# A change to a kernel

A Trainium2 kernel in raw Bass. Each change is traced through the code before it is run; then its result is given, and at the end why.

## The inputs

From the reference program:

~~~python
kernel_name = 'mk_gnn_resnorm_d1_gnn_r8_7c8440'
~~~

The reference program's inputs, by name, type and shape:

~~~text
x: float32 [6250, 128]
src: int32 [200000]
dst: int32 [200000]
edge_attr_256: float32 [200000, 256]
L0_gnn_W1_w: float32 [128, 256]
L0_gnn_W1_b: float32 [128]
L0_gnn_W2_w: float32 [128, 128]
L0_gnn_W2_b: float32 [128]
L0_gnn_W3_w: float32 [128, 128]
L0_gnn_W3_b: float32 [128]
L0_gnn_ln1_g: float32 [128]
L0_gnn_ln1_b: float32 [128]
L0_gnn_d1_w: float32 [512, 128]
L0_gnn_d1_b: float32 [512]
L0_gnn_d2_w: float32 [128, 512]
L0_gnn_d2_b: float32 [128]
L0_gnn_ln2_g: float32 [128]
L0_gnn_ln2_b: float32 [128]
~~~

## The kernel

This version passes the check below.

~~~python
from contextlib import ExitStack
import concourse.bass as bass
from concourse import mybir
ALU = mybir.AluOpType
ACT = mybir.ActivationFunctionType
F32 = mybir.dt.float32
F32R = mybir.dt.float32r
BF16 = mybir.dt.bfloat16
I32 = mybir.dt.int32
P = 128
H = 128
K_IN = 256
KC = K_IN // P
FF = 512
FC = FF // P
NODES = 6250
EDGES = 200000
SCALE = 30.0
EPS = 1e-5
TPB = 4
BLOCK = TPB * P
UNROLL = 4
BLOCKS = -(-EDGES // BLOCK)
TILES = -(-EDGES // P)
PADDED_EDGES = BLOCKS * BLOCK
GROUPS = -(-NODES // (TPB * P))
CPP = GROUPS * TPB
PADDED_NODES = P * CPP
TRASH = PADDED_NODES
ZERO_ROWS = 27
RPP = -(-(CPP + 1) // ZERO_ROWS) * ZERO_ROWS
ROWS = P * RPP
DIV_SHIFT = 14
DIV_MUL = -(-(1 << DIV_SHIFT) // (CPP // 4))
assert CPP % 4 == 0 and all((n // 4 * DIV_MUL) >> DIV_SHIFT == n // CPP for n in range(PADDED_NODES))
assert PADDED_NODES // 4 * DIV_MUL < 1 << 24
FIRST_IDS = 8
TABLES = TPB
WHOLE = 2
PIECE_ROWS = 9
PIECES_AFTER = {2: 2, 3: 2, 4: 2, 5: 2, 6: 2, 7: 2}
FIRST_TABLES = (0, 1) * 4 + (0, 1, 2) * 4 + (0, 1, 2, 3)
NORM3 = 1
NORM2 = 2
PROJECT = 2
FEED = 3
HN = 4
NORM1 = 5
LAYER3 = 6
TURN = 7
TABLES_AHEAD = 8
NORM_LEADS = (NORM1, NORM2, NORM3)
WEIGHT_COLS = {"w1": KC * H, "b1": 1, "w2": H, "w3": H, "d1": FF, "d1b": FC, "d2": FC * H}
ROW_NAMES = ("b3", "g1", "be1", "d2b", "g2", "be2")
class Step:
    def __init__(self, base, n, unroll):
        self.base, self.n, self.unroll = base, n, unroll
        self.slot = n % unroll
    def ahead(self, k):
        return Step(self.base, self.n + k, self.unroll)
    def number(self):
        return self.n if self.base is None else self.base * self.unroll + self.n
    def exists(self, count):
        return self.base is not None or 0 <= self.n < count
def steps(eng, count, unroll, lead, whole=None):
    turns = ((count if whole is None else whole) - lead) // unroll
    loop = turns > 2
    for n in range(-lead, unroll if loop else count):
        yield Step(None, n, unroll)
    if loop:
        with eng.Fori(1, turns) as turn:
            for slot in range(unroll):
                yield Step(turn, slot, unroll)
        for n in range(turns * unroll, count):
            yield Step(None, n, unroll)
def after(eng, sems, step, inc=1, upto=None):
    back = inc - (inc if upto is None else upto)
    if step.base is None:
        if step.n >= 0:
            eng.wait_ge(sems[step.slot], (step.n // step.unroll + 1) * inc - back)
    else:
        assert (step.n // step.unroll + 2) * inc > back
        eng.wait_ge(sems[step.slot], step.base * inc + ((step.n // step.unroll + 1) * inc - back))
def apart(eng):
    eng.nop(nofuse=True)
def build(nc, edges_t, src_cols, x, weights, rows, b2_in, out):
    with ExitStack() as ctx:
        def sb(name, shape, dt=F32):
            return ctx.enter_context(nc.sbuf_tensor(name, shape, dt))
        def ps(name, shape):
            return ctx.enter_context(nc.psum_tensor(name, shape, F32))
        def sem(name):
            return ctx.enter_context(nc.semaphore(name))
        def sems(name, n):
            return [sem(f"{name}{k}") for k in range(n)]
        tables = [nc.dram_tensor(f"node_sums{t}", (ROWS, H), F32, kind="Internal").ap() for t in range(TABLES)]
        rows_ps = ps("rows_ps", [P, TPB, P])
        h1_ps = [ps(f"h1_ps{k}", [P, BLOCK]) for k in range(2)]
        h2_ps = [ps(f"h2_ps{k}", [P, TPB, H]) for k in range(2)]
        sum_ps = [ps(f"sum_ps{k}", [P, TPB, H]) for k in range(2)]
        count_ps = ps("count_ps", [P, CPP])
        ident = sb("ident", [P, P])
        not_before = sb("not_before", [P, P])
        iota_i = sb("iota_i", [P, P], I32)
        iota = sb("iota", [P, P], BF16)
        trash_i = sb("trash_i", [P, 1], I32)
        trash = sb("trash", [P, 1])
        ones3 = sb("ones3", [3, P], BF16)
        zero_h = sb("zero_h", [P, P], BF16)
        x_sb = sb("x_sb", [P, CPP, H])
        zeros = x_sb[:, 0:ZERO_ROWS, :]
        weights_sb = sb("weights_sb", [P, sum(WEIGHT_COLS.values())])
        at, part = 0, {}
        for name, width in WEIGHT_COLS.items():
            part[name] = weights_sb[:, at:at + width]
            at += width
        w1_sb = part["w1"].rearrange("p (k f) -> p k f", k=KC)
        w2_sb, w3_sb, d1_sb, b1_sb, d1b_sb = (part[name] for name in ("w2", "w3", "d1", "b1", "d1b"))
        d2_sb = part["d2"].rearrange("p (c f) -> p c f", c=FC)
        b2_row = sb("b2_row", [3, H])
        b2_rest = sb("b2_rest", [3, 2, H])
        b2_part = sb("b2_part", [3, 3, H], BF16)
        b2_sum = sb("b2_sum", [3, 2, H])
        b2_split = sb("b2_split", [3, H], BF16)
        bcast = sb("bcast", [P, len(ROW_NAMES), H])
        B3, G1, BE1, D2B, G2, BE2 = (bcast[:, k, :] for k in range(len(ROW_NAMES)))
        be1_d2b = sb("be1_d2b", [P, H])
        src_sb = sb("src_sb", [P, BLOCKS, TPB], I32)
        ids = sb("ids", [P, BLOCKS, 3, TPB])
        edge_in = [sb(f"edge_in{k}", [P, KC, BLOCK]) for k in range(UNROLL)]
        ids_now = [sb(f"ids_now{k}", [P, 3, TPB]) for k in range(UNROLL)]
        same = [sb(f"same{k}", [P, TPB, P], F32R) for k in range(UNROLL)]
        rank = [sb(f"rank{k}", [P, TPB]) for k in range(UNROLL)]
        dest_f = [sb(f"dest_f{k}", [P, TPB]) for k in range(UNROLL)]
        dest = [sb(f"dest{k}", [P, TPB], I32) for k in range(UNROLL)]
        hot_p = [sb(f"hot_p{k}", [P, TPB, P], BF16) for k in range(UNROLL)]
        hot_c = [sb(f"hot_c{k}", [P, TPB, CPP], BF16) for k in range(UNROLL)]
        h1 = [sb(f"h1_{k}", [P, BLOCK]) for k in range(2)]
        h2_hi = [sb(f"h2_hi{k}", [P, TPB, H], F32R) for k in range(2)]
        h2_lo = [sb(f"h2_lo{k}", [P, TPB, H], F32R) for k in range(2)]
        sums = [sb(f"sums{k}", [P, TPB, H]) for k in range(UNROLL)]
        tab_in = [sb(f"tab_in{k}", [P, TABLES, TPB, H]) for k in range(2)]
        pair_sum = sb("pair_sum", [P, TABLES // 2, TPB, H])
        agg, hn, hn_t = sums[0:2], sums[2:4], h1
        agg_t = [sb(f"agg_t{k}", [P, BLOCK]) for k in range(2)]
        count_sb = sb("count_sb", [P, CPP])
        xb = sb("xb", [P, CPP, H])
        dh_x = sb("dh_x", [P, TPB, H])
        count_now = sb("count_now", [P, TPB])
        y = [[sb(f"y{k}_{q}", [P, TPB, H]) for q in range(2)] for k in range(3)]
        scaled1 = [sb(f"scaled1_{k}", [P, TPB, H]) for k in range(2)]
        scaled2 = sb("scaled2", [P, TPB, H])
        hb = [sb(f"hb{k}", [P, TPB, H]) for k in range(2)]
        hid = [[edge_in[2 * k + c // KC][:, c % KC, :] for c in range(FC)] for k in range(2)]
        normed = [[sb(f"normed{k}_{q}", [P, TPB, H]) for q in range(2)] for k in range(3)]
        stats = [sb(f"stats{k}", [P, TPB, 6]) for k in range(3)]
        mean_var = [sb(f"mean_var{k}", [P, 3, TPB, 2]) for k in range(2)]
        std = [sb(f"std{k}", [P, 3, TPB]) for k in range(2)]
        rstd = [sb(f"rstd{k}", [P, 3, TPB]) for k in range(2)]
        shift = [sb(f"shift{k}", [P, 3, TPB]) for k in range(2)]
        eps = sb("eps", [P, 1])
        weights_in = sem("weights_in")
        rows_in = sem("rows_in")
        src_in = sems("src_in", 2)
        consts_made = sem("consts_made")
        dve_step = sem("dve_step")
        zeros_made = sem("zeros_made")
        eps_made = sem("eps_made")
        pool_step = sem("pool_step")
        tables_zeroed = sems("tables_zeroed", TABLES)
        pe_const = sem("pe_const")
        edges_in = sems("edges_in", UNROLL)
        ids_ready = sems("ids_ready", UNROLL)
        rows_ready = sems("rows_ready", UNROLL)
        h1_done = sems("h1_done", UNROLL)
        h1_ready = sems("h1_ready", UNROLL)
        h2_done = sems("h2_done", UNROLL)
        h2_hi_ready = sems("h2_hi_ready", UNROLL)
        h2_ready = sems("h2_ready", UNROLL)
        rank_made = sems("rank_made", UNROLL)
        dest_f_made = sems("dest_f_made", UNROLL)
        rows_chosen = sems("rows_chosen", UNROLL)
        sum_done = sems("sum_done", UNROLL)
        sums_ready = sems("sums_ready", UNROLL)
        scattered = [sems(f"scattered{t}_", UNROLL) for t in range(TPB)]
        edges_done = sem("edges_done")
        counts_done = sem("counts_done")
        counts_ready = sem("counts_ready")
        x_all_in = sem("x_all_in")
        tables_in = sems("tables_in", 2)
        pairs_added = sems("pairs_added", 2)
        agg_ready = sems("agg_ready", 2)
        agg_turned = sems("agg_turned", 2)
        agg_t_ready = sems("agg_t_ready", 2)
        dh_done = sems("dh_done", 2)
        dh_x_made = sems("dh_x_made", 2)
        y_made = [sems(f"y{k}_made", 2) for k in range(3)]
        stats_made = [sems(f"stats_made{k}_", 2) for k in range(3)]
        var_ready = [sems(f"var_ready{k}_", 2) for k in range(3)]
        std_ready = sems("std_ready", 2)
        rstd_made = sems("rstd_made", 2)
        shift_ready = sems("shift_ready", 2)
        normed_ready = [sems(f"normed_ready{k}_", 2) for k in range(3)]
        scaled1_made = sems("scaled1_made", 2)
        scaled2_made = sems("scaled2_made", 2)
        hn_ready = sems("hn_ready", 2)
        hb_ready = sems("hb_ready", 2)
        xb_ready = sem("xb_ready")
        row_made = sem("row_made")
        hn_turned = sems("hn_turned", 2)
        hn_t_ready = sems("hn_t_ready", 2)
        hid_done = sems("hid_done", 2)
        hid_ready = sems("hid_ready", 2)
        ff_done = sems("ff_done", 2)
        stored = sems("stored", 2)
        WEIGHTS = 2
        ZERO_DMAS = [RPP // (ZERO_ROWS if t < WHOLE else PIECE_ROWS) for t in range(TABLES)]
        X_GROUPS = 2
        X_DMAS = -(-GROUPS // X_GROUPS)
        PE_CONSTS = 3
        block = ctx.enter_context(nc.Block())
        @block.sync
        def _(sp):
            sp.dma_start(src_sb[:, 0:FIRST_IDS], src_cols[:, 0:FIRST_IDS]).then_inc(src_in[0], 16)
            sp.dma_start(weights_sb[:], weights).then_inc(weights_in, 16)
            sp.dma_start(b2_row[:], b2_in.to_broadcast([3, H])).then_inc(weights_in, 16)
            def load(s):
                after(sp, h1_done, s.ahead(-UNROLL))
                sp.dma_start(edge_in[s.slot][:], edges_t[s.number()]).then_inc(edges_in[s.slot], 16)
            def zero(t, first, count):
                sp.dma_start(tables[t].rearrange("(p r) f -> p r f", p=P)[:, first:first + count],
                             zeros[:, 0:count]).then_inc(tables_zeroed[t], 16)
            pieces = [(t, first) for t in range(WHOLE, TABLES) for first in range(0, RPP, PIECE_ROWS)]
            def load_first(n):
                load(Step(None, n, UNROLL))
                for t, first in [pieces.pop(0) for _ in range(PIECES_AFTER.get(n, 0))]:
                    zero(t, first, PIECE_ROWS)
            load_first(0)
            load_first(1)
            sp.wait_ge(zeros_made, 2)
            for t in range(WHOLE):
                for first in range(0, RPP, ZERO_ROWS):
                    zero(t, first, ZERO_ROWS)
            for n in range(2, UNROLL):
                load_first(n)
            sp.dma_start(src_sb[:, FIRST_IDS:], src_cols[:, FIRST_IDS:]).then_inc(src_in[1], 16)
            sp.dma_start(bcast[:], rows.to_broadcast([P, len(ROW_NAMES) * H]).rearrange(
                "p (k f) -> p k f", f=H)).then_inc(rows_in, 16)
            def load_x(first, count):
                first, end = first * TPB, min(first + count, GROUPS) * TPB
                sp.dma_start(x_sb[:, first:end, :], x.rearrange("(p c) f -> p c f", p=P)[:, first:end]
                             ).then_inc(x_all_in, 16)
            groups_of_x = 0
            for s in steps(sp, BLOCKS, UNROLL, UNROLL, TILES // TPB):
                if s.ahead(UNROLL).exists(BLOCKS):
                    if s.base is not None:
                        load(s.ahead(UNROLL))
                    elif s.n >= 0:
                        load_first(s.n + UNROLL)
                if s.base is None and s.n > BLOCKS - 2 * UNROLL:
                    if groups_of_x == 0:
                        for t in range(TABLES):
                            sp.wait_ge(tables_zeroed[t], 16 * ZERO_DMAS[t])
                    after(sp, h1_done, s)
                    load_x(groups_of_x, X_GROUPS)
                    groups_of_x += X_GROUPS
            while groups_of_x < X_DMAS * X_GROUPS:
                load_x(groups_of_x, X_GROUPS)
                groups_of_x += X_GROUPS
            def nodes(ap, g):
                return ap.rearrange("(p g c) f -> g p c f", g=GROUPS, c=TPB)[g]
            def load_tables(s):
                after(sp, agg_ready, s.ahead(-2))
                for t in range(TABLES):
                    sp.dma_start(tab_in[s.slot][:, t], nodes(tables[t][0:PADDED_NODES], s.number())
                                 ).then_inc(tables_in[s.slot], 16)
            def store(s):
                after(sp, normed_ready[2], s)
                sp.dma_start(nodes(out, s.number()), normed[2][s.slot][:]).then_inc(stored[s.slot], 16)
            sp.wait_ge(edges_done, 1)
            for s in steps(sp, GROUPS, 2, TABLES_AHEAD + 1):
                if s.ahead(TABLES_AHEAD + 1).exists(GROUPS):
                    load_tables(s.ahead(TABLES_AHEAD + 1))
                if s.exists(GROUPS):
                    store(s)
            for q in range(2):
                sp.wait_ge(stored[q], 16 * ((GROUPS + 1 - q) // 2))
        @block.gpsimd
        def _(pool):
            nc.gpsimd.memset(zeros[:, ZERO_ROWS // 2:], 0.0).then_inc(zeros_made, 1)
            nc.gpsimd.memset(ident[:], 0.0).then_inc(pool_step, 1)
            nc.gpsimd.memset(not_before[:], 1.0).then_inc(pool_step, 1)
            pool.wait_ge(pool_step, 2)
            nc.gpsimd.affine_select(out=ident[:], in_=ident[:], compare_op=ALU.not_equal, fill=1.0, base=0,
                                    pattern=[[-1, P]], channel_multiplier=1).then_inc(consts_made, 1)
            nc.gpsimd.affine_select(out=not_before[:], in_=not_before[:], compare_op=ALU.is_ge, fill=0.0, base=0,
                                    pattern=[[-1, P]], channel_multiplier=1).then_inc(consts_made, 1)
            nc.gpsimd.iota(iota_i[:], [[1, P]], base=0, channel_multiplier=0).then_inc(consts_made, 1)
            nc.gpsimd.iota(trash_i[:], [[0, 1]], base=TRASH, channel_multiplier=1).then_inc(consts_made, 1)
            def table_of(tile):
                return FIRST_TABLES[tile] if tile < len(FIRST_TABLES) else tile % TPB
            def wait_for_table(tile):
                before = [i for i in range(tile) if table_of(i) == table_of(tile)]
                if before:
                    after(pool, scattered[before[-1] % TPB], Step(None, before[-1] // TPB, UNROLL), 16)
                else:
                    pool.wait_ge(tables_zeroed[table_of(tile)], 16 * ZERO_DMAS[table_of(tile)])
            def scatter(s):
                after(pool, sums_ready, s)
                after(pool, rows_chosen, s)
                for t in range(TPB if s.base is not None else min(TPB, TILES - s.n * TPB)):
                    if s.base is None:
                        wait_for_table(s.n * TPB + t)
                    else:
                        after(pool, scattered[t], s.ahead(-1), 16)
                    table = tables[t if s.base is not None else table_of(s.n * TPB + t)]
                    apart(pool)
                    pool.indirect_dma_start(
                        table, bass.IndirectOffsetOnAxis(ap=dest[s.slot][:, t:t + 1], axis=0),
                        sums[s.slot][:, t, :], None, compute_op=ALU.add).then_inc(scattered[t][s.slot], 16)
            assert len(FIRST_TABLES) <= (2 * UNROLL - 1) * TPB
            for s in steps(pool, BLOCKS, UNROLL, UNROLL, TILES // TPB):
                if s.ahead(UNROLL).exists(BLOCKS):
                    scatter(s.ahead(UNROLL))
            for t in range(TPB):
                for k in range(UNROLL):
                    pool.wait_ge(scattered[t][k], 16 * len(range(k * TPB + t, TILES, UNROLL * TPB)))
            pool.sem_inc(edges_done, 1)
            def add_tables(s):
                q = s.slot
                after(pool, tables_in, s, 16 * TABLES)
                after(pool, agg_turned, s.ahead(-2))
                after(pool, agg_ready, s.ahead(-1))
                for k in range(TABLES // 2):
                    nc.gpsimd.tensor_tensor(pair_sum[:, k], tab_in[q][:, 2 * k], tab_in[q][:, 2 * k + 1],
                                            ALU.add).then_inc(pairs_added[q], 1)
                after(pool, pairs_added, s, TABLES // 2)
                nc.gpsimd.tensor_tensor(agg[q][:], pair_sum[:, 0], pair_sum[:, 1], ALU.add).then_inc(agg_ready[q], 1)
            def add_d2b(s):
                after(pool, scaled1_made, s)
                after(pool, y_made[1], s.ahead(-2))
                nc.gpsimd.tensor_tensor(hb[s.slot][:], scaled1[s.slot][:], be1_d2b[:].unsqueeze(1).to_broadcast([P, TPB, H]),
                                        ALU.add).then_inc(hb_ready[s.slot], 1)
            def third_input(s):
                q = s.slot
                after(pool, normed_ready[1], s)
                after(pool, y_made[2], s.ahead(-1))
                nc.gpsimd.tensor_tensor(scaled2[:], normed[1][q][:], G2.unsqueeze(1).to_broadcast([P, TPB, H]),
                                        ALU.mult).then_inc(scaled2_made[q], 1)
                after(pool, scaled2_made, s)
                after(pool, normed_ready[2], s.ahead(-2))
                apart(pool)
                nc.gpsimd.tensor_tensor(y[2][q][:], scaled2[:], xb[:, bass.ds(s.number() * TPB, TPB), :],
                                        ALU.add).then_inc(y_made[2][q], 1)
            pool.wait_ge(row_made, 1)
            pool.wait_ge(xb_ready, 1)
            for s in steps(pool, GROUPS, 2, TABLES_AHEAD):
                if s.ahead(NORM3).exists(GROUPS):
                    third_input(s.ahead(NORM3))
                if s.ahead(HN).exists(GROUPS):
                    add_d2b(s.ahead(HN))
                if s.ahead(TABLES_AHEAD).exists(GROUPS):
                    add_tables(s.ahead(TABLES_AHEAD))
        @block.scalar
        def _(act):
            def relu1(s):
                after(act, h1_done, s)
                after(act, h2_done, s.ahead(-2))
                nc.scalar.activation(h1[s.slot % 2][:], h1_ps[s.slot % 2][:], ACT.Relu,
                                     bias=b1_sb[:, 0:1]).then_inc(h1_ready[s.slot], 1)
            def relu2(s):
                after(act, h2_done, s)
                after(act, sum_done, s.ahead(-2))
                nc.scalar.activation(h2_hi[s.slot % 2][:], h2_ps[s.slot % 2][:], ACT.Relu).then_inc(h2_hi_ready[s.slot], 1)
            def take_sums(s):
                after(act, sum_done, s)
                for t in range(TPB):
                    after(act, scattered[t], s.ahead(-UNROLL), 16)
                nc.scalar.copy(sums[s.slot][:], sum_ps[s.slot % 2][:]).then_inc(sums_ready[s.slot], 1)
            act.wait_ge(weights_in, 16 * WEIGHTS)
            for s in steps(act, BLOCKS, UNROLL, 2, TILES // TPB):
                if s.ahead(2).exists(BLOCKS):
                    relu1(s.ahead(2))
                if s.ahead(1).exists(BLOCKS):
                    relu2(s.ahead(1))
                if s.exists(BLOCKS):
                    take_sums(s)
            act.wait_ge(counts_done, 1)
            nc.scalar.mul(count_sb[:], count_ps[:], 1.0 / SCALE).then_inc(counts_ready, 1)
            def take_agg(s):
                after(act, agg_turned, s)
                after(act, dh_done, s.ahead(-2))
                nc.scalar.copy(agg_t[s.slot][:], rows_ps[:].rearrange("p t n -> p (t n)")).then_inc(agg_t_ready[s.slot], 1)
            def take_hn(s):
                after(act, hn_turned, s)
                after(act, hid_done, s.ahead(-2), FC)
                nc.scalar.copy(hn_t[s.slot][:], sum_ps[0][:].rearrange("p t n -> p (t n)")).then_inc(hn_t_ready[s.slot], 1)
            def take_hidden(s, c):
                after(act, hid_done, s, FC, c + 1)
                after(act, ff_done, s.ahead(-2))
                nc.scalar.activation(hid[s.slot][c], h1_ps[c % 2][:], ACT.Relu,
                                     bias=d1b_sb[:, c:c + 1]).then_inc(hid_ready[s.slot], 1)
            def root(step, norms):
                for k, s in norms:
                    after(act, var_ready[k], s)
                q = step.slot
                after(act, rstd_made, step.ahead(-2))
                nc.scalar.activation(std[q][:], mean_var[q][:, :, :, 1], ACT.Sqrt, bias=eps[:, 0:1]
                                     ).then_inc(std_ready[q], 1)
            def normalize(step, k, s):
                q = step.slot
                after(act, shift_ready, step)
                after(act, [scaled1_made, scaled2_made][k] if k < 2 else stored, s.ahead(-2), 1 if k < 2 else 16)
                for t in range(TPB):
                    op = nc.scalar.activation(normed[k][s.slot][:, t, :], y[k][s.slot][:, t, :], ACT.Identity,
                                              bias=shift[q][:, k, t:t + 1], scale=rstd[q][:, k, t:t + 1])
                op.then_inc(normed_ready[k][s.slot], 1)
            act.wait_ge(eps_made, 3)
            def normalize_all(s, of=range(3)):
                for k in of:
                    if s.ahead(NORM_LEADS[k] - 1).exists(GROUPS):
                        normalize(s.ahead(NORM1 - 1), k, s.ahead(NORM_LEADS[k] - 1))
            for s in steps(act, GROUPS, 2, TURN):
                feeds = s.ahead(FEED).exists(GROUPS)
                if feeds:
                    take_hn(s.ahead(FEED))
                for k in range(3):
                    normalize_all(s, [k])
                    if feeds:
                        take_hidden(s.ahead(FEED), k)
                if feeds:
                    take_hidden(s.ahead(FEED), 3)
                if s.ahead(TURN).exists(GROUPS):
                    take_agg(s.ahead(TURN))
                norms = [(k, s.ahead(lead)) for k, lead in enumerate(NORM_LEADS) if s.ahead(lead).exists(GROUPS)]
                if norms:
                    root(s.ahead(NORM1), norms)
        @block.tensor
        def _(pe):
            pe.wait_ge(consts_made, 4)
            pe.wait_ge(weights_in, 16 * WEIGHTS)
            pe.wait_ge(pe_const, PE_CONSTS)
            nc.tensor.matmul(count_ps[:], zero_h[:], zero_h[:, 0:CPP], start=True, stop=False)
            def spread_ids(s):
                after(pe, ids_ready, s)
                after(pe, rank_made, s.ahead(-1))
                for t in range(TPB):
                    mm = nc.tensor.transpose(rows_ps[:, t, :], ids_now[s.slot][:, 0, t:t + 1].to_broadcast([P, P]), ident[:])
                mm.then_inc(rows_ready[s.slot], 1)
            def layer1(s):
                after(pe, edges_in, s, 16)
                after(pe, h1_ready, s.ahead(-2))
                for k in range(KC):
                    mm = nc.tensor.matmul(h1_ps[s.slot % 2][:], w1_sb[:, k, :], edge_in[s.slot][:, k, :],
                                          start=(k == 0), stop=(k == KC - 1))
                mm.then_inc(h1_done[s.slot], 1)
            def layer2(s):
                after(pe, h1_ready, s)
                after(pe, h2_ready, s.ahead(-2))
                h2o = h2_ps[s.slot % 2]
                nc.tensor.matmul(h2o[:], ones3[:], b2_split[:].unsqueeze(1).to_broadcast([3, TPB, H]),
                                 start=True, stop=False)
                for t in range(TPB):
                    mm = nc.tensor.matmul(h2o[:, t, :], h1[s.slot % 2][:, t * P:(t + 1) * P], w2_sb[:],
                                          start=False, stop=(t == TPB - 1))
                mm.then_inc(h2_done[s.slot], 1)
            def sum_same(s):
                after(pe, rank_made, s)
                after(pe, h2_ready, s)
                after(pe, sums_ready, s.ahead(-2))
                for t in range(TPB):
                    for part in (h2_hi, h2_lo):
                        nc.tensor.matmul(sum_ps[s.slot % 2][:, t, :], same[s.slot][:, t, :], part[s.slot % 2][:, t, :],
                                         start=(part is h2_hi), stop=(part is h2_lo))
                after(pe, rows_chosen, s)
                for t in range(TPB):
                    mm = nc.tensor.matmul(count_ps[:], hot_p[s.slot][:, t, :], hot_c[s.slot][:, t, :],
                                          start=False, stop=False)
                mm.then_inc(sum_done[s.slot], 1)
            for s in steps(pe, BLOCKS, UNROLL, 2, TILES // TPB):
                if s.ahead(2).exists(BLOCKS):
                    spread_ids(s.ahead(2))
                    layer1(s.ahead(2))
                if s.ahead(1).exists(BLOCKS):
                    layer2(s.ahead(1))
                if s.exists(BLOCKS):
                    sum_same(s)
            nc.tensor.matmul(count_ps[:], zero_h[:], zero_h[:, 0:CPP], start=False, stop=True).then_inc(counts_done, 1)
            last = Step(None, BLOCKS - 1, UNROLL)
            after(pe, rank_made, last)
            after(pe, h2_ready, last)
            after(pe, sums_ready, last)
            after(pe, sums_ready, last.ahead(-1))
            def turn_agg(s):
                after(pe, agg_ready, s)
                after(pe, agg_t_ready, s.ahead(-1))
                for t in range(TPB):
                    mm = nc.tensor.transpose(rows_ps[:, t, :], agg[s.slot][:, t, :], ident[:])
                mm.then_inc(agg_turned[s.slot], 1)
            def layer3(s):
                after(pe, agg_t_ready, s)
                after(pe, dh_x_made, s.ahead(-1))
                for t in range(TPB):
                    mm = nc.tensor.matmul(h2_ps[0][:, t, :], agg_t[s.slot][:, t * P:(t + 1) * P], w3_sb[:],
                                          start=True, stop=True)
                mm.then_inc(dh_done[s.slot], 1)
            def turn_hn(s):
                after(pe, hn_ready, s)
                after(pe, hn_t_ready, s.ahead(-1))
                for t in range(TPB):
                    mm = nc.tensor.transpose(sum_ps[0][:, t, :], hn[s.slot][:, t, :], ident[:])
                mm.then_inc(hn_turned[s.slot], 1)
            def hidden(s, c):
                if c == 0:
                    after(pe, hn_t_ready, s)
                if c < 2:
                    after(pe, hid_ready, s.ahead(-1), FC, c + 3)
                else:
                    after(pe, hid_ready, s, FC, c - 1)
                nc.tensor.matmul(h1_ps[c % 2][:], d1_sb[:, c * P:(c + 1) * P], hn_t[s.slot][:],
                                 start=True, stop=True).then_inc(hid_done[s.slot], 1)
            def project(s, t):
                if t == 0:
                    after(pe, y_made[1], s.ahead(-1))
                    after(pe, hid_ready, s, FC)
                for c in range(FC):
                    mm = nc.tensor.matmul(h2_ps[1][:, t, :], hid[s.slot][c][:, t * P:(t + 1) * P], d2_sb[:, c, :],
                                          start=(c == 0), stop=(c == FC - 1))
                if t == TPB - 1:
                    mm.then_inc(ff_done[s.slot], 1)
            for s in steps(pe, GROUPS, 2, TURN):
                if s.ahead(FEED).exists(GROUPS):
                    turn_hn(s.ahead(FEED))
                for k in range(TPB):
                    if s.ahead(FEED).exists(GROUPS):
                        hidden(s.ahead(FEED), k)
                    if s.ahead(PROJECT).exists(GROUPS):
                        project(s.ahead(PROJECT), k)
                if s.ahead(LAYER3).exists(GROUPS):
                    layer3(s.ahead(LAYER3))
                if s.ahead(TURN).exists(GROUPS):
                    turn_agg(s.ahead(TURN))
        @block.vector
        def _(dve):
            half = ZERO_ROWS // 2
            nc.vector.memset(zeros[:, 0:half], 0.0).then_inc(zeros_made, 1)
            nc.vector.memset(eps[:], EPS).then_inc(eps_made, 1)
            for q in range(2):
                nc.vector.memset(mean_var[q][:], 1.0).then_inc(eps_made, 1)
            nc.vector.memset(zero_h[:], 0.0).then_inc(pe_const, 1)
            nc.vector.memset(ones3[:], 1.0).then_inc(pe_const, 1)
            done = [0]
            def then(instruction):
                done[0] += 1
                instruction.then_inc(dve_step, 1)
                dve.wait_ge(dve_step, done[0])
            def work_out_ids(a, b):
                node, part, col = (ids[:, a:b, k, :] for k in range(3))
                div = src_sb[:, a:b]
                then(nc.vector.tensor_copy(node, div))
                then(nc.vector.tensor_scalar(div, div, 2, None, ALU.logical_shift_right))
                then(nc.vector.tensor_scalar(div, div, DIV_MUL, None, ALU.mult))
                then(nc.vector.tensor_scalar(div, div, DIV_SHIFT, None, ALU.logical_shift_right))
                then(nc.vector.tensor_copy(part, div))
                then(nc.vector.scalar_tensor_tensor(out=col, in0=part, scalar=-float(CPP), in1=node,
                                                    op0=ALU.mult, op1=ALU.add))
            dve.wait_ge(src_in[0], 16)
            work_out_ids(0, FIRST_IDS)
            dve.wait_ge(consts_made, 4)
            then(nc.vector.tensor_copy(iota[:], iota_i[:]))
            then(nc.vector.tensor_copy(trash[:], trash_i[:]))
            dve.wait_ge(weights_in, 16 * WEIGHTS)
            then(nc.vector.tensor_copy(b2_part[:, 0], b2_row[:]))
            then(nc.vector.tensor_tensor(b2_rest[:, 0], b2_row[:], b2_part[:, 0], ALU.subtract))
            then(nc.vector.tensor_copy(b2_part[:, 1], b2_rest[:, 0]))
            then(nc.vector.tensor_tensor(b2_rest[:, 1], b2_rest[:, 0], b2_part[:, 1], ALU.subtract))
            then(nc.vector.tensor_copy(b2_part[:, 2], b2_rest[:, 1]))
            then(nc.vector.tensor_scalar(b2_sum[:, 0], b2_part[:, 0], ident[0:3, 0:1], None, ALU.mult))
            then(nc.vector.scalar_tensor_tensor(out=b2_sum[:, 1], in0=b2_part[:, 1], scalar=ident[0:3, 1:2],
                                                in1=b2_sum[:, 0], op0=ALU.mult, op1=ALU.add))
            nc.vector.scalar_tensor_tensor(out=b2_split[:], in0=b2_part[:, 2], scalar=ident[0:3, 2:3],
                                           in1=b2_sum[:, 1], op0=ALU.mult, op1=ALU.add).then_inc(pe_const, 1)
            def take_ids(s):
                after(dve, rows_ready, s.ahead(-UNROLL))
                after(dve, rows_chosen, s.ahead(-UNROLL))
                nc.vector.tensor_copy(ids_now[s.slot][:], ids[:, s.number()]).then_inc(ids_ready[s.slot], 1)
            def compare(s):
                k = s.slot
                after(dve, rows_ready, s)
                after(dve, ids_ready, s)
                after(dve, sum_done, s.ahead(-UNROLL))
                for t in range(TPB):
                    op = nc.vector.scalar_tensor_tensor(
                        out=same[k][:, t, :], in0=rows_ps[:, t, :], scalar=ids_now[k][:, 0, t:t + 1],
                        in1=not_before[:], op0=ALU.is_equal, op1=ALU.mult, accum_out=rank[k][:, t:t + 1])
                op.then_inc(rank_made[k], 1)
            def choose_rows(s):
                k = s.slot
                for t in range(TPB):
                    after(dve, scattered[t], s.ahead(-UNROLL), 16)
                after(dve, rank_made, s)
                nc.vector.tensor_scalar(dest_f[k][:], rank[k][:], 1.5, trash[:, 0:1],
                                        ALU.is_gt, ALU.mult).then_inc(dest_f_made[k], 1)
                after(dve, dest_f_made, s)
                nc.vector.tensor_tensor(dest[k][:], dest_f[k][:], ids_now[k][:, 0, :], ALU.max).then_inc(rows_chosen[k], 1)
            def one_hot(s):
                k = s.slot
                for t in range(TPB):
                    nc.vector.tensor_scalar(hot_p[k][:, t, :], iota[:], ids_now[k][:, 1, t:t + 1], None, ALU.is_equal)
                    nc.vector.tensor_scalar(hot_c[k][:, t, :], iota[:, 0:CPP], ids_now[k][:, 2, t:t + 1],
                                                 None, ALU.is_equal)
            def low_part(s):
                after(dve, h2_hi_ready, s)
                after(dve, sum_done, s.ahead(-2))
                nc.vector.scalar_tensor_tensor(out=h2_lo[s.slot % 2][:], in0=h2_ps[s.slot % 2][:], scalar=0.0,
                                               in1=h2_hi[s.slot % 2][:].bitcast(F32), op0=ALU.max,
                                               op1=ALU.subtract).then_inc(h2_ready[s.slot], 1)
            for s in steps(dve, BLOCKS, UNROLL, 3, TILES // TPB):
                if s.ahead(3).exists(BLOCKS):
                    take_ids(s.ahead(3))
                if s.ahead(2).exists(BLOCKS):
                    compare(s.ahead(2))
                if s.base is None and s.n == UNROLL - 1:
                    dve.wait_ge(src_in[1], 16)
                    work_out_ids(FIRST_IDS, BLOCKS)
                    dve.wait_ge(rows_in, 16)
                    nc.vector.tensor_tensor(be1_d2b[:], BE1, D2B, ALU.add).then_inc(row_made, 1)
                if s.ahead(1).exists(BLOCKS):
                    low_part(s.ahead(1))
                if s.ahead(2).exists(BLOCKS):
                    one_hot(s.ahead(2))
                    choose_rows(s.ahead(2))
            dve.wait_ge(x_all_in, 16 * X_DMAS)
            nc.vector.tensor_tensor(xb[:], x_sb[:], BE2.unsqueeze(1).to_broadcast([P, CPP, H]), ALU.add).then_inc(xb_ready, 1)
            def row_over(ap):
                return ap.unsqueeze(1).to_broadcast([P, TPB, H])
            def statistics(k, s):
                after(dve, y_made[k], s)
                after(dve, var_ready[k], s.ahead(-1))
                for t in range(TPB):
                    op = nc.vector.bn_stats(stats[k][:, t, :], y[k][s.slot][:, t, :])
                op.then_inc(stats_made[k][s.slot], 1)
            def variance(step, k, s):
                q = step.slot
                after(dve, stats_made[k], s)
                after(dve, shift_ready, step.ahead(-2))
                apart(dve)
                for t in range(TPB):
                    op = nc.vector.bn_aggr(mean_var[q][:, k, t, :], stats[k][:, t, :])
                op.then_inc(var_ready[k][s.slot], 1)
            def first_input(s):
                q, c = s.slot, s.number() * TPB
                after(dve, dh_done, s)
                after(dve, y_made[0], s.ahead(-1))
                nc.vector.tensor_copy(count_now[:], count_sb[:, bass.ds(c, TPB)])
                nc.vector.scalar_tensor_tensor(out=dh_x[:], in0=h2_ps[0][:], scalar=1.0 / SCALE,
                                               in1=x_sb[:, bass.ds(c, TPB), :], op0=ALU.mult,
                                               op1=ALU.add).then_inc(dh_x_made[q], 1)
                after(dve, dh_x_made, s)
                after(dve, normed_ready[0], s.ahead(-2))
                for t in range(TPB):
                    op = nc.vector.scalar_tensor_tensor(out=y[0][q][:, t, :], in0=B3, scalar=count_now[:, t:t + 1],
                                                        in1=dh_x[:, t, :], op0=ALU.mult, op1=ALU.add)
                op.then_inc(y_made[0][q], 1)
            def scale_first(s):
                after(dve, normed_ready[0], s)
                after(dve, hn_ready, s.ahead(-2))
                after(dve, hb_ready, s.ahead(-2))
                nc.vector.tensor_tensor(scaled1[s.slot][:], normed[0][s.slot][:], row_over(G1),
                                        ALU.mult).then_inc(scaled1_made[s.slot], 1)
            def shift_first(s):
                after(dve, scaled1_made, s)
                after(dve, hn_turned, s.ahead(-2))
                nc.vector.tensor_tensor(hn[s.slot][:], scaled1[s.slot][:], row_over(BE1),
                                        ALU.add).then_inc(hn_ready[s.slot], 1)
            def second_input(s):
                q = s.slot
                after(dve, ff_done, s)
                after(dve, hb_ready, s)
                after(dve, normed_ready[1], s.ahead(-2))
                nc.vector.tensor_tensor(y[1][q][:], h2_ps[1][:], hb[q][:], ALU.add).then_inc(y_made[1][q], 1)
            def reciprocals(step, s):
                q = step.slot
                after(dve, std_ready, step)
                for k, lead in enumerate(NORM_LEADS):
                    if s.ahead(lead - 2).exists(GROUPS):
                        after(dve, normed_ready[k], s.ahead(lead - 2))
                nc.vector.reciprocal(rstd[q][:], std[q][:]).then_inc(rstd_made[q], 1)
                after(dve, rstd_made, step)
                nc.vector.scalar_tensor_tensor(out=shift[q][:], in0=mean_var[q][:, :, :, 0], scalar=-1.0, in1=rstd[q][:],
                                               op0=ALU.mult, op1=ALU.mult).then_inc(shift_ready[q], 1)
            dve.wait_ge(counts_ready, 1)
            for s in steps(dve, GROUPS, 2, NORM1):
                step = s.ahead(NORM1)
                first, second, third, scales = (s.ahead(lead) for lead in (NORM1, NORM2, NORM3, HN))
                if first.exists(GROUPS):
                    first_input(first)
                    statistics(0, first)
                if scales.exists(GROUPS):
                    scale_first(scales)
                if first.exists(GROUPS):
                    variance(step, 0, first)
                if scales.exists(GROUPS):
                    shift_first(scales)
                if third.exists(GROUPS):
                    statistics(2, third)
                if second.exists(GROUPS):
                    second_input(second)
                if third.exists(GROUPS):
                    variance(step, 2, third)
                if second.exists(GROUPS):
                    statistics(1, second)
                    variance(step, 1, second)
                if first.exists(GROUPS) or third.exists(GROUPS):
                    reciprocals(step, s)
def kernel(x, src, dst, edge_attr_256, L0_gnn_W1_w, L0_gnn_W1_b, L0_gnn_W2_w, L0_gnn_W2_b, L0_gnn_W3_w,
           L0_gnn_W3_b, L0_gnn_ln1_g, L0_gnn_ln1_b, L0_gnn_d1_w, L0_gnn_d1_b, L0_gnn_d2_w, L0_gnn_d2_b,
           L0_gnn_ln2_g, L0_gnn_ln2_b):
    import numpy as np
    import concourse.bacc as bacc
    from concourse.bass_utils import run_bass_kernel_spmd
    def chunks(a):
        t = np.asarray(a).T
        return t.reshape(-1, P, t.shape[1]).transpose(1, 0, 2).reshape(P, -1)
    def row(a):
        return np.asarray(a).reshape(1, -1)
    def column(a, n=P):
        return np.ascontiguousarray(np.asarray(a).reshape(-1, n).T)
    edge_pad = PADDED_EDGES - EDGES
    edges = np.pad(np.asarray(edge_attr_256), ((0, edge_pad), (0, 0)))
    edges_t = np.ascontiguousarray(edges.reshape(BLOCKS, BLOCK, KC, P).transpose(0, 3, 2, 1))
    src_cols = column(np.pad(np.asarray(src), (0, edge_pad), constant_values=NODES)).reshape(P, BLOCKS, TPB)
    by_partition = {
        "w1": chunks(L0_gnn_W1_w), "b1": column(L0_gnn_W1_b), "w2": chunks(L0_gnn_W2_w),
        "w3": chunks(L0_gnn_W3_w), "d1": chunks(L0_gnn_d1_w), "d1b": column(L0_gnn_d1_b),
        "d2": chunks(L0_gnn_d2_w),
    }
    arrays = {
        "edges_t": edges_t,
        "src_cols": src_cols,
        "x": np.pad(np.asarray(x), ((0, PADDED_NODES - NODES), (0, 0))),
        "weights": np.concatenate([by_partition[name] for name in WEIGHT_COLS], axis=1),
        "rows": np.concatenate([row(a) for a in (L0_gnn_W3_b, L0_gnn_ln1_g, L0_gnn_ln1_b, L0_gnn_d2_b,
                                                 L0_gnn_ln2_g, L0_gnn_ln2_b)], axis=1),
        "b2_in": row(L0_gnn_W2_b),
    }
    nc = bacc.Bacc("TRN2", target_bir_lowering=False, num_devices=1)
    aps = {n: nc.dram_tensor(n, a.shape, mybir.dt.from_np(a.dtype), kind="ExternalInput").ap()
           for n, a in arrays.items()}
    out = nc.dram_tensor("out", (PADDED_NODES, H), F32, kind="ExternalOutput").ap()
    build(nc, out=out, **aps)
    result = run_bass_kernel_spmd(nc, [arrays], core_ids=[0])
    return result.results[0]["out"][:NODES]
~~~

## The check

Each version is built for the chip and then run in the instruction-level simulator with its race detector on. The run must end, and the outputs must be finite and agree with the reference within bounds. A version can fail by a data race, a semaphore race, a deadlock, NaN or inf, wrong values, a read of memory that it has not written, or a refusal by the build. The simulator fills memory that was never written with NaN and refuses most reads of bytes that still belong to an earlier tile. The race detector takes semaphore waits and drains, with what follows from them, as order. Queue order serves between TensorE's matmuls and transposes, except in the row-tile case below; on another engine it does not order a compute instruction's write after an earlier compute instruction's read, whatever the distance. It also counts as data races, when nothing orders them, two engines on one PSUM bank and 32-partition quadrant, reads included; two matmuls from different row tiles of one tiling mode into one bank and quadrant; and two Pool instructions in which different Q7 cores both read or both write the same 16 partitions, the cores being counted from each operand's start partition. A wait on an engine's compute instruction covers its earlier compute instructions. Most reads of SBUF or PSUM bytes last written under another tensor's name are refused, padding included.

## Change 1, to the kernel above

~~~diff
--- before.py
+++ after.py
@@ -38,8 +38,9 @@
 TABLES = TPB
 WHOLE = 2
 PIECE_ROWS = 9
-PIECES_AFTER = {2: 2, 3: 2, 4: 2, 5: 2, 6: 2, 7: 2}
-FIRST_TABLES = (0, 1) * 4 + (0, 1, 2) * 4 + (0, 1, 2, 3)
+PACE = 2
+AHEAD_OF_PIECES = 5
+FIRST_TABLES = (0, 1) * 7 + (2, 0, 1) * 4
 NORM3 = 1
 NORM2 = 2
 PROJECT = 2
@@ -62,13 +63,13 @@
         return self.n if self.base is None else self.base * self.unroll + self.n
     def exists(self, count):
         return self.base is not None or 0 <= self.n < count
-def steps(eng, count, unroll, lead, whole=None):
+def steps(eng, count, unroll, lead, whole=None, first_turn=1):
     turns = ((count if whole is None else whole) - lead) // unroll
-    loop = turns > 2
-    for n in range(-lead, unroll if loop else count):
+    loop = turns > first_turn + 1
+    for n in range(-lead, first_turn * unroll if loop else count):
         yield Step(None, n, unroll)
     if loop:
-        with eng.Fori(1, turns) as turn:
+        with eng.Fori(first_turn, turns) as turn:
             for slot in range(unroll):
                 yield Step(turn, slot, unroll)
         for n in range(turns * unroll, count):
@@ -230,19 +231,25 @@
             def zero(t, first, count):
                 sp.dma_start(tables[t].rearrange("(p r) f -> p r f", p=P)[:, first:first + count],
                              zeros[:, 0:count]).then_inc(tables_zeroed[t], 16)
-            pieces = [(t, first) for t in range(WHOLE, TABLES) for first in range(0, RPP, PIECE_ROWS)]
-            def load_first(n):
-                load(Step(None, n, UNROLL))
-                for t, first in [pieces.pop(0) for _ in range(PIECES_AFTER.get(n, 0))]:
-                    zero(t, first, PIECE_ROWS)
-            load_first(0)
-            load_first(1)
+            load(Step(None, 0, UNROLL))
+            load(Step(None, 1, UNROLL))
             sp.wait_ge(zeros_made, 2)
             for t in range(WHOLE):
                 for first in range(0, RPP, ZERO_ROWS):
                     zero(t, first, ZERO_ROWS)
-            for n in range(2, UNROLL):
-                load_first(n)
+                if t == 0:
+                    load(Step(None, 2, UNROLL))
+            for n in range(3, AHEAD_OF_PIECES):
+                load(Step(None, n, UNROLL))
+            pieces = [(t, first) for t in range(WHOLE, TABLES) for first in range(0, RPP, PIECE_ROWS)]
+            loaded = AHEAD_OF_PIECES
+            for k, (t, first) in enumerate(pieces):
+                tile = k * PACE
+                if tile % TPB == 0:
+                    load(Step(None, loaded, UNROLL))
+                    loaded += 1
+                after(sp, scattered[tile % TPB], Step(None, tile // TPB, UNROLL), 16)
+                zero(t, first, PIECE_ROWS)
             sp.dma_start(src_sb[:, FIRST_IDS:], src_cols[:, FIRST_IDS:]).then_inc(src_in[1], 16)
             sp.dma_start(bcast[:], rows.to_broadcast([P, len(ROW_NAMES) * H]).rearrange(
                 "p (k f) -> p k f", f=H)).then_inc(rows_in, 16)
@@ -251,12 +258,12 @@
                 sp.dma_start(x_sb[:, first:end, :], x.rearrange("(p c) f -> p c f", p=P)[:, first:end]
                              ).then_inc(x_all_in, 16)
             groups_of_x = 0
-            for s in steps(sp, BLOCKS, UNROLL, UNROLL, TILES // TPB):
+            for s in steps(sp, BLOCKS, UNROLL, UNROLL, TILES // TPB, first_turn=2):
                 if s.ahead(UNROLL).exists(BLOCKS):
                     if s.base is not None:
                         load(s.ahead(UNROLL))
-                    elif s.n >= 0:
-                        load_first(s.n + UNROLL)
+                    elif s.n + UNROLL >= loaded:
+                        load(s.ahead(UNROLL))
                 if s.base is None and s.n > BLOCKS - 2 * UNROLL:
                     if groups_of_x == 0:
                         for t in range(TABLES):
~~~

### Trace

1. The diff, hunk by hunk.
- Constants: `PIECES_AFTER` goes; `PACE = 2` and `AHEAD_OF_PIECES = 5` come. `FIRST_TABLES` becomes `(0, 1) * 7 + (2, 0, 1) * 4`, which sets the DRAM table each early tile scatters into.
- `steps` gains `first_turn=1`: the static prologue runs to `first_turn * unroll` and the loop starts at `first_turn`.
- Sync queue, start: loads 0 and 1, zeroing of tables 0 and 1 with load 2 between them, loads 3 and 4, then 12 pieces of tables 2 and 3 with loads interleaved. Each piece now waits on `scattered`. It touches `edge_in`, `tables_zeroed`, `h1_done` and `scattered`.
- Sync queue, main loop: `first_turn=2`, with loads below `loaded` skipped.

2. Constants. `BLOCKS` = 391, `TILES` = 1563, `TILES // TPB` = 390, `CPP` = 52, `RPP` = 54. `ZERO_DMAS` = [2, 2, 6, 6]. There are 12 pieces: k = 0..5 zero table 2 and k = 6..11 zero table 3. `FIRST_TABLES` has 14 + 12 = 26 entries, and the assert limit is (2·4−1)·4 = 28, so it holds.

3. Table order. Table 2 is first used at tile 14, then at 17, 20 and 23. From tile 26 on `tile % TPB` rules: 26 is table 2, and 27 is the first use of table 3. `wait_for_table` takes the last earlier tile of the same table: tile 2 waits for tile 0, tile 26 for tile 23, tile 28 for tile 24. Tiles 14 and 27 have none before them and wait for `tables_zeroed` at 16·6 = 96. The Pool prologue covers n = −4..3, that is blocks 0..7 and tiles 0..31, so all 26 entries are static. In the loop, block 8 tile t waits for block 7 tile t, and tiles 28..31 already use tables 0..3. Every scatter-add is ordered after the previous one into its table and after the zeroing.

4. `steps` with `first_turn=2` on the sync queue: `turns` = (390 − 4)//4 = 96, and 96 > 3, so there is a loop. The prologue is n = −4..7. The pieces load blocks 5..10 (k = 0, 2, 4, 6, 8, 10), leaving `loaded` = 11. In the prologue `s.n + UNROLL >= 11` holds only for n = 7, so block 11 is loaded there. The loop's first trip is base 2, slot 0: number 2·4 + 4 = 12, with a wait on `h1_done[0]` for 2 + 1 = 3, which is block 8's count. Every block is loaded exactly once. The other callers keep `first_turn=1`, which gives the old bounds (`turns > 2`, range to `unroll`, `Fori(1, turns)`).

5. Are the new loads safe for `edge_in`? Load 5 waits for `h1_done[1]` ≥ 1 (block 1), and load 10 for `h1_done[2]` ≥ 2 (block 6). Each slot's matmul has finished reading before its refill. Closed by `after(sp, h1_done, s.ahead(-UNROLL))`.

6. The piece waits, in values. With `tile = k * PACE`:
- k = 0: tile 0, `scattered[0][0]` ≥ 16.
- k = 5: tile 10, `scattered[2][2]` ≥ 16.
- k = 7: tile 14, `scattered[2][3]` ≥ 16.
- k = 8: tile 16, block 4, `scattered[0][0]` ≥ (4//4 + 1)·16 = 32.
- k = 11: tile 22, block 5, `scattered[2][1]` ≥ 32.

Could an increment of block 4 stand in for one of block 0? No: `take_sums(4)` first waits for all four of block 0's scatters.

7. Can a scatter need a piece that waits for that scatter? Table 2 is complete after piece 5, which waits for tile 10; its first user is tile 14. Table 3 is complete after piece 11, which waits for tile 22; its first user is tile 27. On the tables alone there is no cycle.

8. What else does the sync queue hold back while it sits in the piece loop? The next line after the loop is `sp.dma_start(src_sb[:, FIRST_IDS:], src_cols[:, FIRST_IDS:]).then_inc(src_in[1], 16)`. It formerly followed loads 2 and 3 and the first four pieces, with no wait on any scatter. It now comes after all 12 waits, the last for block 5's tile 22. Who waits for `src_in[1]`, and when?

9. The Vector queue: `steps(dve, BLOCKS, UNROLL, 3, ...)` has a static prologue n = −3..3. At n = 3, `s.base is None and s.n == UNROLL - 1` is true. The order in that step is `take_ids(6)`, `compare(5)`, `dve.wait_ge(src_in[1], 16)`, `work_out_ids(FIRST_IDS, BLOCKS)`, the `rows_in` wait, then `low_part(4)`, `one_hot(5)`, `choose_rows(5)`. At n = 2 the step ran `low_part(3)` and `choose_rows(4)`. So `low_part(4)`, which increments `h2_ready[0]` for block 4, stands behind the wait on `src_in[1]`.

10. How far can scatters go without `low_part(4)`?
- PE `sum_same(4)` begins with `after(pe, h2_ready, s)`: `h2_ready[0]` ≥ 2, and only `low_part(4)` supplies the second increment.
- Without it `sum_done` of block 4 is not raised, so ACT `take_sums(4)` stays at `after(act, sum_done, s)`.
- Pool `scatter(4)` stays at `after(pool, sums_ready, s)`.

Blocks 0..3 (tiles 0..15) are the last that can scatter.

11. Meet the two sides. Pieces 0..7 wait for tiles 0..14 and pass. Loads 5..9 need at most `h1_done` of block 5, which `layer1(5)` gives at PE step n = 3, ahead of `sum_same(4)`. At k = 8 load 9 is issued, and then the sync queue waits for `scattered[0][0]` ≥ 32, which is block 4's tile 16. That needs `low_part(4)`, which needs `src_in[1]`, which the sync queue issues only after k = 8..11. The value stays at 16.

12. Is there another supplier for either wait? `src_in[1]` is incremented only by that one `dma_start`, and `scattered[0][0]` only by scatters of tile 0 of blocks 0, 4, 8 and so on. The DMA page of the Trainium skill says that a wait happens on the issuing sequencer before dispatch, so the later DMA cannot slip past it. `rows_in` is behind the same place and would close a second cycle: its DMA is also after the loop, and DVE waits for it in the same step.

13. Remaining places. Zeroing of tables 0 and 1 still follows `sp.wait_ge(zeros_made, 2)`, and the pieces follow on the same queue. The `x_sb` loads that overwrite `zeros` still wait for all `tables_zeroed`. Blocks 0..7 use `FIRST_IDS` = 8 columns, already read from the first ids DMA, so nothing unwritten is read before the stop. The new operands have the shapes of the old ones.

14. Weighing: table choice, counts and load numbering close. The one fault is the cycle sync (tile 16) → Pool → ACT → PE → DVE `low_part(4)` → `src_in[1]` → sync. It depends on no timing, because every link is a wait or a queue's own order, and no race was found ahead of it. The forecast is that the run stops with the sync queue at piece 8 and DVE in step n = 3: a deadlock.

Verdict before the run: it deadlocks (chance of passing: 2 in 100).

### Result

The version deadlocked.

~~~text
DeadlockException: Deadlock detected!
simulate(): machine quiescent with 11 timeline(s) still parked — deadlock:
  Core 0: DVE waits for SP, SP waits for PL, PL waits for ACT, ACT waits for PE, PE waits for DVE.
  The program has branches, so an instruction said to be still to come may never run.
  Core 0: DVE is stuck at I-2530 (TensorCopy, kernel.py:567): src_in1 (Sem103) is 0 and must be >= 16. SP I-102 (DMACopy, kernel.py:253) would add 16, but comes 5 instructions after I-93, where SP is stuck.
  Core 0: SP is stuck at I-93 (DMACopy, kernel.py:232): scattered0_0 (Sem166) is 16 and must be >= 32. PL I-371 (DMACopy, kernel.py:325) would add 16, but comes 3 instructions after I-367, where PL is stuck; 2 more instructions would add to it.
  Core 0: PL is stuck at I-367 (EventSemaphore, just before kernel.py:325): sums_ready0 (Sem162) is 1 and must be >= 2. ACT I-909 (TensorCopy, kernel.py:386) would add 1, but comes 3 instructions after I-904, where ACT is stuck; 1 more instruction would add to it.
  Cor
~~~

## Trying a fix

Step 11 found it: DVE I-2530 sees `src_in1` at 0; SP, which would add 16 at I-102, sits at I-93, `scattered0_0` 16 of 32. The message is cut after ACT. Both input DMAs must precede the piece waits, `rows_in` included, since DVE needs it in that step.

~~~diff
--- before.py
+++ after.py
@@ -243,4 +243,7 @@
                 load(Step(None, n, UNROLL))
             pieces = [(t, first) for t in range(WHOLE, TABLES) for first in range(0, RPP, PIECE_ROWS)]
+            sp.dma_start(src_sb[:, FIRST_IDS:], src_cols[:, FIRST_IDS:]).then_inc(src_in[1], 16)
+            sp.dma_start(bcast[:], rows.to_broadcast([P, len(ROW_NAMES) * H]).rearrange(
+                "p (k f) -> p k f", f=H)).then_inc(rows_in, 16)
             loaded = AHEAD_OF_PIECES
             for k, (t, first) in enumerate(pieces):
@@ -251,7 +254,4 @@
                 after(sp, scattered[tile % TPB], Step(None, tile // TPB, UNROLL), 16)
                 zero(t, first, PIECE_ROWS)
-            sp.dma_start(src_sb[:, FIRST_IDS:], src_cols[:, FIRST_IDS:]).then_inc(src_in[1], 16)
-            sp.dma_start(bcast[:], rows.to_broadcast([P, len(ROW_NAMES) * H]).rearrange(
-                "p (k f) -> p k f", f=H)).then_inc(rows_in, 16)
             def load_x(first, count):
                 first, end = first * TPB, min(first + count, GROUPS) * TPB
~~~

Both DMAs now follow load 4, whose wait needs only block 0's `h1_done`, so DVE can run `low_part(4)`. The last piece waits for block 5, whose `sum_same(5)` stands behind `layer1(7)`; load 7 is issued at k = 4. Counts, destinations and sizes stay the same, and `src_sb` columns from 8 on are untouched by the first ids work. The remaining risk is a semaphore race hidden by the stop, but reused `scattered` counts are ordered through `take_sums`. Chance of passing: 92 in 100.

The patched version passed the check.

The pass confirms that the stop is gone; the patched version was not run on a chip. The patch cures the fault and keeps the paced pieces, but the two input DMAs now stand ahead of all the zeroing of tables 2 and 3; they still follow that of tables 0 and 1. "must precede the piece waits" is too strong: ahead of the k = 8 wait is enough. DVE's `rows_in` wait could instead move past its edge loop.

## Why change 1 failed

The deciding rule is in the code: each wait and each queue's own order. A queue must issue what another engine needs before it waits for progress that depends on it.

The `src_in[1]` and DVE lines also stand in the first passing kernel. There the pieces had no scatter waits, so nothing ahead of the id load on that queue depended on block 4. By these rules a chip would hang too; not run.

The trace in hindsight. The forecast was right. Step 11 decided it, by meeting piece 8 with the DVE wait that steps 8 to 10 had located.

One detail of step 10 is false: `sum_same(4)` does not begin with `after(pe, h2_ready, s)`. The line `after(pe, rank_made, s)` stands before it, but `compare(4)` has met that wait at DVE step n = 2, so PE still stops at `h2_ready`.

The recount holds: 26 table entries, `turns` = 96, loads 5 to 10 in the piece loop, block 11 at n = 7, block 12 on the first loop trip.

The second cycle over `rows_in` in step 12 follows from the code, but the message does not reach it. The patched version removes that cycle as well, because it issues the DMA ahead of the pieces. Its pass also agrees with steps 3 to 7, whose table order, load and piece-wait lines it keeps.

To carry over. When waits on late progress are added to a queue, list every later instruction on that queue and check whether an engine that must make that progress waits for one of them before it can make it, at each such semaphore.
